# A change to a kernel

A Trainium2 kernel in raw Bass. Each change is traced through the code before it is run; then its result is given, and at the end why.

## The inputs

The reference program's inputs, by name, type and shape:

~~~text
x: float32 [3125, 256]
src: int32 [50000]
dst: int32 [50000]
edge_attr_16: float32 [50000, 16]
edge_type_3: int32 [50000]
node_type_6: int32 [3125]
L0_gnn_Wk: float32 [6, 256, 256]
L0_gnn_bk: float32 [6, 256]
L0_gnn_Wq: float32 [6, 256, 256]
L0_gnn_bq: float32 [6, 256]
L0_gnn_Wv: float32 [6, 256, 256]
L0_gnn_bv: float32 [6, 256]
L0_gnn_relation_pri: float32 [3, 8]
L0_gnn_Wa: float32 [3, 32, 32]
L0_gnn_Wm: float32 [3, 32, 32]
L0_gnn_ln_g: float32 [256]
L0_gnn_ln_b: float32 [256]
L0_mix_Wqkv: float32 [768, 256]
L0_mix_ln1_g: float32 [256]
L0_mix_ln1_b: float32 [256]
L0_mix_W1: float32 [256, 256]
L0_mix_b1: float32 [256]
L0_mix_W2: float32 [256, 256]
L0_mix_b2: float32 [256]
L0_mix_ln2_g: float32 [256]
L0_mix_ln2_b: float32 [256]
L0_ffn_attention_mask: float32 [8, 1, 1, 128]
L0_ffn_wr: float32 [256, 1]
L0_ffn_br: float32 [1]
L0_ffn_w1: float32 [256, 1024]
L0_ffn_b1: float32 [1024]
L0_ffn_w2: float32 [1024, 256]
L0_ffn_b2: float32 [256]
~~~

## The kernel

This version passes the check below. Parts that the changes do not touch are left out, as marked.

~~~python
from contextlib import ExitStack
import numpy as np
import concourse.bass as bass
import concourse.mybir as mybir
F32 = mybir.dt.float32
I32 = mybir.dt.int32
BF16 = mybir.dt.bfloat16
ALU = mybir.AluOpType
ACT = mybir.ActivationFunctionType
AX = mybir.AxisListType.X
ds = bass.ds
P = 128
N, D = 3125, 256
C = D // P
H, DK = 8, 32
NTY, ETY = 6, 3
TH = ETY * H
# ... lines 18 to 33 left out
KW = WN * ETY
NPASS = -(-N // (2 * WN))
ERAW = -(-ET // P)
UN, CG = 6, 3
HP = P // 2
SEARCH_AT = 6
SEARCH_STEPS = 4 + NT + 4
NU = -(-NG // UN)
NCK = -(-NG // CG)
RW = 2 * WN
CR = CG * RW
# ... lines 45 to 60 left out
def build(nc, a, out):
# ... lines 62 to 64 left out
    q_d = scratch("q_scratch", (NP + NS * P, ETY * D))
# ... lines 66 to 72 left out
    with ExitStack() as ctx:
        def sb(name, shape, dt=F32):
            return ctx.enter_context(nc.sbuf_tensor(name, shape, dt))
# ... lines 76 to 107 left out
        bd_m = sb("bd_m", [P, ETY, P])
# ... lines 109 to 115 left out
        mask3 = sb("mask3", [P, ET, ETY], BF16)
# ... lines 117 to 136 left out
        bd_a = big.take(C, ETY, HP)
# ... lines 138 to 214 left out
        tab_q = edge.take(2, ETY * D)
# ... lines 216 to 256 left out
        selT = edge.take(C, ETY, P)
# ... lines 258 to 272 left out
        stg = [big.take(C, ETY, UN * RW) for _ in range(2)]
        keep = big.take(2, UN // CG, D)
        fsp = big.take(C, ETY, NG)
# ... lines 276 to 299 left out
        psum = ctx.enter_context(nc.psum_tensor("ps", [P, 8 * 512], F32))
        ps = [psum[:, i * 512:(i + 1) * 512] for i in range(8)]
        hslot = [psum[:, i * 1024:(i + 1) * 1024] for i in range(2)]
# ... lines 303 to 350 left out
        def at_least(eng, event, count):
            if count > 0:
                eng.wait_ge(event, count)
        def halves(v):
            return v.rearrange("p (g k) -> p g k", k=2)
        def window_marks(c, dve, dist_t, in_t):
            c(dve.scalar_tensor_tensor(in_t, dist_t, 0.0, valid[:, :], ALU.is_ge, ALU.mult))
            c(dve.scalar_tensor_tensor(in_t, dist_t, float(WN), in_t, ALU.is_lt, ALU.mult))
            c(dve.scalar_tensor_tensor(dist_t, dist_t, float(ETY), typf[:, :], ALU.mult, ALU.add))
            c(dve.scalar_tensor_tensor(dist_t, dist_t, 1.0, in_t, ALU.add, ALU.mult))
            c(dve.tensor_scalar(keyb[:, :], dist_t, -1.0, None, ALU.add))
        def type_marks(c, dve, in_t, tmp):
            for t in range(ETY):
# ... lines 364 to 399 left out
        with nc.Block() as block:
            @block.sync
            def _(sp):
# ... lines 403 to 441 left out
                for g in range(P // DK):
                    sp.dma_start(bd_a[g * DK:(g + 1) * DK, 0, :, g % 2 * DK:(g % 2 + 1) * DK],
                                 a["gnn_WaT"].rearrange("t k d -> k t d")).then_inc(s_bd, 16)
                    sp.dma_start(bd_m[g * DK:(g + 1) * DK, :, g * DK:(g + 1) * DK],
# ... lines 446 to 456 left out
                for t in range(ETY):
# ... lines 458 to 481 left out
                sp.wait_ge(s_padst, 16 * (ETY + ERAW))
# ... lines 483 to 486 left out
            def _(pool):
                c = Chain(pool, pc)
                pool.memset(raw[:, 0:2, ERAW - 1, :], 0)
                pool.memset(raw[:, 2, ERAW - 1, :], ETY)
# ... lines 491 to 595 left out
            def _(act):
# ... lines 597 to 608 left out
                def front(t):
# ... lines 610 to 612 left out
                    act.activation(cols[:, :, t * P:(t + 1) * P], chunks(ps[t % 2][:, 0:D]), ACT.Copy).then_inc(cols_done, 1)
                front(0)
                for t in range(NT):
                    front(t + 1)
                    act.wait_ge(k_ps, t + 1)
                    at_least(act, exp_done, t - 1)
                    act.activation(kmin[:, t % 2, :], ps[2 + t % 2][:, 0:D], ACT.Relu, scale=-1.0).then_inc(min_done, 1)
                    at_least(act, kf_done, t - 1)
# ... lines 621 to 627 left out
                for ch in range(C):
                    ins = act.activation(state[:, ch, :], ps[5 + ch][:, 0:D + 1], ACT.Copy)
                ins.then_inc(s_state, 1)
                def turn_in(t):
# ... lines 632 to 635 left out
                    act.activation(xgT[:, t.k, :], ps[0][:, 0:D], ACT.Copy).then_inc(g_Tc, 1)
                def weights(t):
# ... lines 638 to 642 left out
                    act.activation(wq[:, t.k, :].rearrange("p (c o) -> p c o", c=C),
                                   wall[:, ds(ty, 1), :, 2 * D:3 * D].rearrange("p a c o -> p (a c) o"), ACT.Copy
                                   ).then_inc(g_w, 1)
                def q_out(t):
# ... lines 647 to 650 left out
                    for hf in range(2):
                        ins = act.activation(tab_q[:, t.k, :].rearrange("p (t c h n) -> p c t h n", c=C, h=2, n=HP)
                                             [:, :, :, hf, :],
                                             ps[3 + hf][:, 0:C * ETY * HP].rearrange("p (c t n) -> p c t n", c=C, t=ETY),
                                             ACT.Copy)
# ... lines 656 to 660 left out
                act.activation(stateT.rearrange("p c k -> p (c k)"), ps[4][:, :], ACT.Copy).then_inc(s_state, 1)
# ... lines 662 to 708 left out
            def _(pe):
# ... lines 710 to 716 left out
                def front(t):
# ... lines 718 to 720 left out
                    at_least(pe, cols_done, t - 1)
# ... lines 722 to 733 left out
                def turn_edges(j, turn):
                    pe.wait_ge(s_rawf, 1)
                    at_least(pe, s_edge, turn)
# ... lines 737 to 742 left out
                for t in range(NT):
# ... lines 744 to 746 left out
                    at_least(pe, kf_done, t - 1)
# ... lines 748 to 790 left out
                def by_type(t):
# ... lines 792 to 797 left out
                    for ch in range(C):
                        for hf in range(2):
                            r = slice(hf * HP, (hf + 1) * HP)
                            ins = pe.matmul(ps[3 + hf][:, ch * ETY * HP:(ch + 1) * ETY * HP], qT[r, t.k, ch * P:(ch + 1) * P],
# ... lines 802 to 905 left out
            def _(dve):
                c = Chain(dve, vc)
                dve.memset(bd_a, 0.0)
                dve.memset(bd_m[:, :, :], 0.0).then_inc(s_bdz, 1)
# ... lines 910 to 978 left out
                def bases():
# ... lines 980 to 984 left out
                    dve.tensor_scalar(base_q[:, :], base0, float(ETY), None, ALU.mult)
# ... lines 986 to 1012 left out
                def scaled_blocks():
# ... lines 1014 to 1019 left out
                    for ch in (1, 0):
                        for hf in range(2):
                            r = slice(hf * HP, (hf + 1) * HP)
                            h = 4 * ch + 2 * hf
                            c(dve.tensor_tensor(bd_a[r, ch, :, :].rearrange("p t (h d) -> p t h d", d=DK),
                                                bd_a[r, 0, :, :].rearrange("p t (h d) -> p t h d", d=DK),
                                                pri[r, :].rearrange("p (t h d) -> p t h d", t=ETY, d=1)
                                                [:, :, h:h + 2, :].to_broadcast([HP, ETY, 2, DK]), ALU.mult))
# ... lines 1028 to 1031 left out
                for t in range(NT):
                    at_least(dve, acc_done, t - 1)
# ... lines 1034 to 1207 left out
            qr_ps = [psum[:, (4 + 2 * u) * 512:(6 + 2 * u) * 512] for u in range(2)]
# ... lines 1209 to 1213 left out
            def _(sp):
                def q_window(g):
                    s, u = g % QRING, g // QRING
                    at_least(sp, qd, g - QRING + 1)
                    for hg in range(2):
                        at = sp.value_load(base_q[0:1, 2 * g + hg:2 * g + hg + 1], min_val=0, max_val=ETY * (NP - KW // ETY - 1))
                        sp.dma_start(qwin[64 * hg:64 * hg + 64, s, :], q_rows[ds(at, 64), :]).then_inc(qin[s], 16)
                def keys(b):
# ... lines 1222 to 1224 left out
                    at_least(sp, ab, 2 * (b - KRING) + 2)
# ... lines 1226 to 1250 left out
            def _(pool):
                def rows_of(g):
                    s = g % RING
                    at_least(pool, yd, g - RING + 1)
# ... lines 1255 to 1269 left out
                for ch in range(C):
                    v = selT[:, ch, :, :].rearrange("p t (g d) -> p t g d", d=DK)
                    c(pool.affine_select(out=v, in_=v, compare_op=ALU.not_equal, fill=1.0, base=-4 * ch,
                                         pattern=[[-H, ETY], [-1, 4], [0, DK]], channel_multiplier=1))
# ... lines 1274 to 1278 left out
                with pool.If(n > 1):
# ... lines 1280 to 1283 left out
                    with pool.Fori(0, NB) as b:
# ... lines 1285 to 1291 left out
                        for k in range(BT):
# ... lines 1293 to 1295 left out
                            pool.indirect_dma_start(fb_q[:, k, :], None, q_rows[0:N * ETY, :],
# ... lines 1297 to 1301 left out
            def _(act):
                def distances(g):
# ... lines 1304 to 1307 left out
                    at_least(act, oh, g)
                    act.activation(dist, keyr[:, b % KRING, g % 2, :], ACT.Abs, bias=iota_n[:, :]).then_inc(ab, 1)
                    at_least(act, qd, g - 1)
                    act.wait_ge(ab, g + 1)
                    act.activation(ohT[:, g % 2, :], dist, ACT.Relu, bias=ones[:, 0:1], scale=-1.0).then_inc(oh, 1)
                def onehots(g):
# ... lines 1314 to 1318 left out
                    at_least(act, oc, g)
# ... lines 1320 to 1324 left out
                    at_least(act, yd, g - RING + 1)
# ... lines 1326 to 1328 left out
                def exponentials(b):
# ... lines 1330 to 1332 left out
                    at_least(act, zz, b - 1)
                    at_least(act, ws, b - 1)
                    act.activation(ex[:, b % 2, :], s3[:, b % 2, 0:BT * TH], ACT.Exp).then_inc(exd, 1)
                def keep_rows(g):
# ... lines 1337 to 1342 left out
                    act.activation(rows_of_sums(g), sums_of(g), ACT.Copy).then_inc(ye, 1)
                def keep_sums(g):
# ... lines 1345 to 1347 left out
                    act.activation(ustore[:, g, :, :].rearrange("p c (g k) -> p c g k", g=2),
                                   sums_of(g).rearrange("p (c g k) -> p c g k", c=C, g=2)[:, :, :, 0:KW], ACT.Copy
# ... lines 1350 to 1379 left out
                act.activation(zsb[0:4 * TH, :], z_ps, ACT.Copy).then_inc(s_zk, 1)
# ... lines 1381 to 1392 left out
            def _(pe):
                def target_rows(g):
# ... lines 1395 to 1399 left out
                    at_least(pe, pr, g - 1)
# ... lines 1401 to 1406 left out
                def window_sums(g):
# ... lines 1408 to 1411 left out
                    at_least(pe, ue, g if g < NG - 3 else g - 1)
# ... lines 1413 to 1436 left out
                def turn_maxima(b):
# ... lines 1438 to 1440 left out
                    at_least(pe, mr, b)
                    pe.transpose(ps[1][:, 0:P], mx[:, b % 2, :], ident[:, :]).then_inc(mT, 1)
                def spread_maxima(b):
# ... lines 1444 to 1446 left out
                    at_least(pe, sbt, b)
# ... lines 1448 to 1509 left out
            def _(dve):
# ... lines 1511 to 1529 left out
                def mark(b):
# ... lines 1531 to 1533 left out
                    at_least(dve, exd, b - 1)
                    dve.tensor_tensor(s3[:, b % 2, 0:BT * TH].rearrange("p (k t h) -> p k t h", t=ETY, h=H),
                                      scr[:, b % 2, :].rearrange("p (k t h) -> p k t h", t=1, h=H).to_broadcast([P, BT, ETY, H]),
                                      mask3[:, BT * b:BT * (b + 1), :].rearrange("p k (t h) -> p k t h", h=1)
                                      .to_broadcast([P, BT, ETY, H]), ALU.add).then_inc(mk, 1)
                def maxima(b):
# ... lines 1540 to 1542 left out
                    at_least(dve, mT, b - 1)
# ... lines 1544 to 1557 left out
                def weights(b):
# ... lines 1559 to 1561 left out
                    dve.tensor_reduce(wgt[:, b % 2, :].rearrange("p (k h) -> p k h", h=H),
                                      ex[:, b % 2, :].rearrange("p (k t h) -> p k h t", t=ETY, h=H), AX, ALU.add
# ... lines 1564 to 1677 left out
                with dve.If(n > 1):
                    c1, c2, cw = Chain(dve, fb_v1), Chain(dve, fb_v2), Chain(dve, fb_f2)
                    dve.sem_inc(fb_c, 1)
                    c1(dve.tensor_scalar(fb_in, typf[:, :], float(ETY - 1), None, ALU.min))
                    c1(dve.scalar_tensor_tensor(fb_f, dstf[:, :], float(ETY), fb_in, ALU.mult, ALU.add))
# ... lines 1683 to 1694 left out
                    c1(dve.tensor_tensor(fb_s3.rearrange("p e (t h) -> p e t h", h=H),
                                         fb_s.rearrange("p e (t h) -> p e t h", t=1).to_broadcast([P, ET, ETY, H]),
                                         mask3[:, :, :].rearrange("p e (t h) -> p e t h", h=1).to_broadcast([P, ET, ETY, H]),
                                         ALU.add))
                    c1(dve.tensor_reduce(mx[:, 0, 0:TH], fb_s3.rearrange("p e j -> p j e"), AX, ALU.max))
                    dve.tensor_scalar(mx[:, 0, 0:TH], mx[:, 0, 0:TH], EMPTY, None, ALU.max).then_inc(fb_e, 1)
                    dve.wait_ge(fb_e, 2)
                    dve.tensor_reduce(fb_mT[0:TH, :], mT_ps, AX, ALU.max).then_inc(fb_e, 1)
                    dve.wait_ge(fb_f1, 1)
                    dve.tensor_tensor(fb_s3, fb_s3, mB_ps.rearrange("p (e j) -> p e j", e=1).to_broadcast([P, ET, TH]),
                                      ALU.subtract).then_inc(fb_f1, 1)
                    dve.wait_ge(fb_n, 1)
                    dve.tensor_reduce(fb_m, fb_s3.rearrange("p e j -> p j e"), AX, ALU.add).then_inc(fb_g, 1)
                    dve.tensor_reduce(fb_w, fb_s3.rearrange("p e (t h) -> p e h t", t=ETY), AX, ALU.add)
                    c1(dve.memset(zsb[:, :], 0.0))
                    dve.wait_ge(fb_o, 1)
                    dve.tensor_copy(zsb[0:TH, 0:1], ps[1][0:TH, 160:161])
                    dve.wait_ge(fb_e, 3)
                    dve.tensor_copy(mall[0:TH, :], fb_mT[0:TH, :].to_broadcast([TH, NB]))
                    dve.wait_ge(fb_v3, 1)
                    dve.tensor_copy(fb_iota, fb_acc.bitcast(I32).rearrange("p a b -> p (a b)")[:, 0:KW + 1])
                    dve.tensor_scalar(base_i[:, :], base_i[:, :], NP - WN, None, ALU.min)
                    c1(dve.memset(fb_off, 0.0))
                    c1(dve.memset(ustore, 0.0))
                    dve.sem_inc(fb_k, 1)
                    dve.sem_inc(fb_p, 1)
                    with dve.Fori(0, NPASS) as r:
                        for hg in range(2):
                            cw.turn(2 * r + hg, 9)
                            cw(dve.tensor_scalar(fb_f, dstf[:, :], fb_off, None, ALU.subtract))
                            window_marks(cw, dve, fb_f, fb_in)
                            cw(dve.tensor_scalar(fb_off, fb_off, float(WN), None, ALU.add))
                            cw(dve.memset(fb_acc, 0.0))
                            settle(dve)
                            with dve.Fori(0, NB) as b:
                                i = (2 * r + hg) * NB + b
                                dve.wait_ge(fb_h, 16 * (i + 1))
                                settle(dve)
                                dve.tensor_tensor(fb_oh, fb_iota.rearrange("p (k m) -> p k m", k=1).to_broadcast([P, BT, KW + 1]),
                                                  keyb[:, ds(b * BT, BT)].rearrange("p (k m) -> p k m", m=1)
                                                  .to_broadcast([P, BT, KW + 1]), ALU.is_equal)
                                v = fb_v.rearrange("p k (h d) -> p k h d", d=DK)
                                dve.tensor_tensor(v, v, fb_w[:, ds(b * BT, BT), :].rearrange("p k (h d) -> p k h d", d=1)
                                                  .to_broadcast([P, BT, H, DK]), ALU.mult).then_inc(fb_i, 1)
                                dve.wait_ge(fb_j, i + 1)
                                dve.wait_ge(fb_k, i + 1)
                                settle(dve)
                                dve.tensor_tensor(fb_acc, fb_acc, sum_ps[:, 0:C * 64].rearrange("p (c m) -> p c m", c=C),
                                                  ALU.add).then_inc(fb_k, 1)
                            dve.wait_ge(fb_k, (2 * r + hg + 1) * NB + 1)
                            settle(dve)
                            cw(dve.tensor_copy(
                                ustore[:, ds(r, 1), :, hg * KW:(hg + 1) * KW].rearrange("p a c k -> p (a c) k"),
                                fb_acc[:, :, 0:KW]))
                            settle(dve)
                    dve.wait_ge(fb_v3, 2)
                    first_index(c1)
                    float_bases(c1)
                    for step in range(SEARCH_STEPS):
                        search(c1, step, 2)
        new_stage()
        vc, pc = sem("vector_step"), sem("pool_step")
        s_mneg, s_fexp, s_fz, s_fac, s_fsp, s_fspc = (sem(n) for n in (
            "maxima_negated", "factors_exp", "totals_ps", "factors", "factors_ps", "factors_ready"))
        s_zrow, s_zst = sem("zero_row"), sem("zero_row_stored")
        sc_first, sc_second, ck_ps, ck_kept = (sem(n) for n in (
            "scaled_first", "scaled_second", "rows_ps", "rows_kept"))
        ck_st, mix_in = pair("rows_stored"), sem("mix_in")
        s_fw, s_head, s_tails = sem("ffn_weights_in"), pair("heads_in"), pair("tails_in")
        s_total, s_totalk, s_totalst = pair("totals_ps"), pair("totals_kept"), sem("totals_stored")
        ga_in, xn_in = ([sem(f"{n}{k}") for k in range(GR)] for n in ("agg_in", "xn_in"))
        ad, st3, v3, r3, g1, gs, st4, v4, r4, x3d, rwd, gt = (sem(n) for n in (
            "with_xn", "gnn_stats", "gnn_var", "gnn_rstd", "gained", "summed", "ffn_stats", "ffn_var", "ffn_rstd",
            "xf", "row", "gate"))
        x3_T, x3_Tc, h_ps, hd, y_in, y_ok, out_ok, out_st = (sem(n) for n in (
            "xf_turned", "xf_copied", "h_ps", "h", "y_ps", "y", "out", "out_stored"))
        s_const3, s_cnt, s_tot, s_eq, s_eqsum, vsel = (sem(n) for n in (
            "select_constants", "counted", "counts_summed", "equals_marked", "equals_summed", "select_step"))
        rows, cols = rows_c, cols_c
        def unit_groups(k):
# ... lines 1775 to 1780 stand in the diff
            n, g0 = unit_groups(k), k * UN
            return eng.tensor_tensor(stg[k % 2][:, ch, :, 0:n * RW].rearrange("p t (g m) -> p t g m", g=n),
                                     ustore[:, g0:g0 + n, ch, :].rearrange("p g (m t) -> p t g m", t=ETY),
                                     fsp[:, ch, :, g0:g0 + n].rearrange("p t (g m) -> p t g m", m=1)
                                     .to_broadcast([P, ETY, n, RW]), ALU.mult)
        def period(p):
            return range(max(0, GT * p - 1), min(NT, GT * p + GT - 1))
        def period_of(t):
            return (t + 1) // GT
        def place(t):
            return t - period(period_of(t))[0]
        def nodes_in(p):
            return min(N, (period(p)[-1] + 1) * P) - period(p)[0] * P
        def up_slot(p, q):
            return q + (p > 0) + sum(NQ + (len(period(r - 1)) if r > 1 else 0) for r in range(p))
        def y_slot(t):
            p = period_of(t)
            return place(t) + (NQ if p == 0 else up_slot(p + 1, NQ if p + 1 < NPER else 0))
        tiles_for = {up_slot(p, q): period(p)[-1] + 1 for p in range(NPER) for q in range(NQ)}
        def turned(slot):
            n = 1 + (TURNS[0] * (slot + 1) // TURNS[1] if slot >= NQ else 0)
            return min(NT, max(n, tiles_for.get(slot + 1, 0)))
        def normed_before(t):
            return GT - (-TURNS[0] * (y_slot(t) + 1) // TURNS[1])
        with nc.Block() as block:
            @block.sync
            def _(sp):
                sp.dma_start(rows[:, :, :], mix_d.rearrange("(t p) d -> p t d", p=P)).then_inc(mix_in, 16)
                def load_heads(part):
                    sp.dma_start(heads[0:HW, part, :],
                                 agg_d[1 + part * HW * WN:1 + (part + 1) * HW * WN, :].rearrange("(p s) d -> p s d", s=WN)[:, 0, :]
                                 ).then_inc(s_head[part], 16)
                sp.dma_start(fw1, a["L0_ffn_w1"].rearrange("(c p) f -> p c f", p=P)).then_inc(s_fw, 16)
                sp.dma_start(fw2, a["L0_ffn_w2"].rearrange("(j p) d -> p j d", p=P)).then_inc(s_fw, 16)
                sp.wait_ge(s_zrow, 1)
                sp.dma_start(agg_d[0:1, :], zrow[0:1, :]).then_inc(s_zst, 16)
                for k in range(NU):
                    sp.wait_ge(ck_kept, chunks_through(k))
                    ck0 = k * (UN // CG)
                    full = sum(1 for ck in range(ck0, chunks_through(k)) if chunk_groups(ck) == CG)
                    if full:
                        sp.dma_start(agg_d[1 + ck0 * CR:1 + (ck0 + full) * CR, :].rearrange("(c p) d -> p c d", p=CR),
                                     keep[0:CR, k % 2, 0:full, :]).then_inc(ck_st[k % 2], 16)
                    else:
                        n = chunk_groups(ck0) * RW
                        sp.dma_start(agg_d[1 + ck0 * CR:1 + ck0 * CR + n, :], keep[0:n, k % 2, 0, :]).then_inc(ck_st[k % 2], 16)
                    if k == HALF_AT + 2:
                        for i in range(2):
                            sp.wait_ge(ck_st[i], 16 * ((HALF_AT + 2 - i) // 2))
                        load_heads(0)
                for i in range(2):
                    sp.wait_ge(ck_st[i], 16 * ((NU + 1 - i) // 2))
                load_heads(1)
                def load_xn(t):
                    at_least(sp, ad, t - GR + 1)
                    sp.dma_start(xn[:, t % GR, :], xn_d[t * P:(t + 1) * P, :]).then_inc(xn_in[t % GR], 16)
                sp.wait_ge(sc_first, NU)
                sp.wait_ge(sc_second, NU)
                for t in range(GR):
                    load_xn(t)
                for m in range(2):
                    sp.wait_ge(s_totalk[m], 1)
                    sp.dma_start(agg_d[T_AT + m * HW:T_AT + (m + 1) * HW, :], total[0:HW, m, :]).then_inc(s_totalst, 16)
                sp.wait_ge(s_totalst, 32)
                for t in range(GR, NT):
                    load_xn(t)
                for t in range(NT):
                    n = P if t < NT - 1 else LAST
                    sp.wait_ge(out_ok, t + 1)
                    sp.dma_start(out[t * P:t * P + n, :], rows[0:n, t, :]).then_inc(out_st, 16)
                sp.wait_ge(out_st, 16 * NT)
            @block.gpsimd
            def _(pool):
                c = Chain(pool, pc)
                pool.wait_ge(s_zst, 16)
                for i in range(2):
                    pool.wait_ge(ck_st[i], 16 * ((HALF_AT + 2 - i) // 2))
                def load_tails(part):
                    pool.indirect_dma_start(tails[0:HW, part, :], None, agg_d[0:1 + (T_AT - 1 if part else (HALF_AT + 1) * UN * RW), :],
                                            bass.IndirectOffsetOnAxis(ap=tail_i[0:HW, part:part + 1], axis=0)
                                            ).then_inc(s_tails[part], 16)
                load_tails(0)
                pool.wait_ge(sc_first, NU)
                pool.wait_ge(sc_second, NU)
                pool.iota(digits_i, pattern=[[1, 15]], base=1, channel_multiplier=0)
                pool.memset(flip_i, -1)
                pool.memset(top_i, -2 ** 31)
                c(pool.memset(limit, -BIG))
                c(pool.memset(tri3, 1.0))
                c(pool.affine_select(out=tri3, in_=tri3, compare_op=ALU.is_ge, fill=0.0, base=-1,
                                     pattern=[[1, P]], channel_multiplier=-1))
                pool.affine_select(out=limit, in_=limit, compare_op=ALU.is_ge, fill=BIG, base=LAST - 1,
                                   pattern=[[0, 1]], channel_multiplier=-1).then_inc(s_const3, 1)
                for i in range(2):
                    pool.wait_ge(ck_st[i], 16 * ((NU + 1 - i) // 2))
                load_tails(1)
                def gather(t):
                    if t >= NT:
                        return
                    at_least(pool, g1, t - GR + 1)
                    pool.indirect_dma_start(ga[:, t % GR, :], None, agg_d[0:AR, :],
                                            bass.IndirectOffsetOnAxis(ap=node_i3[:, t:t + 1], axis=0)
                                            ).then_inc(ga_in[t % GR], 16)
                def root(t, ready, mv, rs, done):
                    if not 0 <= t < NT:
                        return
                    pool.wait_ge(ready, t + 1)
                    pool.tensor_scalar(rs[:, t % 3, 1:2], mv[:, t % 3, 1:2], EPS_LN, None, ALU.add).then_inc(done, 1)
                    pool.wait_ge(done, 2 * t + 1)
                    pool.tensor_tensor(rs[:, t % 3, 0:1], rs[:, t % 3, 1:2], nhalf[:, 0:1], ALU.pow).then_inc(done, 1)
                pool.wait_ge(s_totalst, 32)
                for t in range(3):
                    gather(t)
                root(0, v3, mv3, rs3, r3)
                root(1, v3, mv3, rs3, r3)
                gather(3)
                root(0, v4, mv4, rs4, r4)
                gather(4)
                root(2, v3, mv3, rs3, r3)
                for t in range(1, NT, 2):
                    if t > 1:
                        root(t, v3, mv3, rs3, r3)
                        root(t + 1, v3, mv3, rs3, r3)
                    root(t, v4, mv4, rs4, r4)
                    root(t + 1, v4, mv4, rs4, r4)
                    gather(t + 4)
                    gather(t + 5)
            @block.scalar
            def _(act):
                act.wait_ge(s_mneg, 1)
                act.activation(fexp[0:TH, :], mall[0:TH, :], ACT.Exp, bias=mneg[0:TH, :]).then_inc(s_fexp, 1)
                for ch in range(C):
                    act.wait_ge(s_fsp, ch + 1)
                    act.activation(fsp[:, ch, :, :].rearrange("p t (b u) -> p (t b) u", u=2),
                                   ps[1 + ch][:, 0:ETY * NB].rearrange("p (a u) -> p a u", u=1).to_broadcast([P, ETY * NB, 2]),
                                   ACT.Copy).then_inc(s_fspc, 1)
                for ck in range(NCK):
# ... lines 1918 to 1924 stand in the diff
                    act.wait_ge(x3_T, t + 1)
                    act.activation(cols[:, :, t * P:(t + 1) * P], chunks(ps[6 + t % 2][:, 0:D]), ACT.Copy).then_inc(x3_Tc, 1)
                def puts(first, last):
                    for t in range(first, last):
                        put(t)
                    return max(first, last)
                def gelu(p, q):
                    w = nodes_in(p)
                    at_least(act, y_in, period(p - 1)[0] if p else 0)
                    act.wait_ge(h_ps, p * NQ + q + 1)
                    for j in range(FS):
                        f = q * FS + j
                        ins = act.activation(fh[:, p % 2, f, 0:w], hslot[q % 2][:, j * GT * P:j * GT * P + w],
                                             ACT.Gelu_apprx_tanh, bias=fb1[:, f:f + 1])
                    ins.then_inc(hd, 1)
                n = puts(0, 1)
                for p in range(NPER + 1):
                    if p == 1:
                        n = puts(n, turned(y_slot(0)))
                    if p < NPER:
                        for q in range(NQ):
                            gelu(p, q)
                            n = puts(n, turned(up_slot(p, q)))
                    if p > 1:
                        for t in period(p - 1):
                            n = puts(n, turned(y_slot(t)))
            @block.tensor
            def _(pe):
                pe.matmul(ps[0][0:TH, 0:NB], sel96[0:4 * TH, :], zsb[0:4 * TH, :], start=True, stop=True).then_inc(s_fz, 1)
                pe.wait_ge(s_fac, 1)
                for ch in range(C):
                    for t in range(ETY):
                        ins = pe.matmul(ps[1 + ch][:, t * NB:(t + 1) * NB], selT[0:TH, ch, t, :], fac[0:TH, :],
                                        start=True, stop=True)
# ... lines 1959 to 1970 stand in the diff
                    for m in range(2):
                        pe.matmul(ps[m][0:HW, 0:D], same_h[part][:, m * HW:(m + 1) * HW], heads[0:HW, part, :],
                                  start=(part == 0), stop=False)
                    pe.wait_ge(s_tails[part], 16)
                    for m in range(2):
                        ins = pe.matmul(ps[m][0:HW, 0:D], same_t[part][:, m * HW:(m + 1) * HW], tails[0:HW, part, :],
                                        start=False, stop=(part == 1))
                        if part == 1:
                            ins.then_inc(s_total[m], 1)
                def turn(t):
                    pe.wait_ge(x3d, t + 1)
                    at_least(pe, x3_Tc, t - 1)
                    for ch in range(C):
                        ins = pe.transpose(ps[6 + t % 2][:, ch * P:(ch + 1) * P], x3[:, t % XR, ch * P:(ch + 1) * P], ident[:, :])
                    ins.then_inc(x3_T, 1)
                def turns(first, last):
                    for t in range(first, last):
                        turn(t)
                    return max(first, last)
                def up(p, q):
                    w = nodes_in(p)
                    at = period(p)[0] * P
                    pe.wait_ge(x3_Tc, period(p)[-1] + 1)
                    at_least(pe, hd, p * NQ + q - 1)
                    for j in range(FS):
                        f = q * FS + j
                        for ch in range(C):
                            ins = pe.matmul(hslot[q % 2][:, j * GT * P:j * GT * P + w], fw1[:, ch, f * P:(f + 1) * P],
                                            cols[:, ch, at:at + w], start=(ch == 0), stop=(ch == C - 1))
                    ins.then_inc(h_ps, 1)
                def down(t):
                    p, at = period_of(t), place(t) * P
                    pe.wait_ge(hd, (p + 1) * NQ)
                    at_least(pe, y_ok, t - 1)
                    m = P if t < NT - 1 else LAST
                    for f in range(FJ):
                        ins = pe.matmul(ps[4 + t % 2][0:m, 0:D], fh[:, p % 2, f, at:at + m], fw2[:, f, :],
                                        start=(f == 0), stop=(f == FJ - 1))
                    ins.then_inc(y_in, 1)
                def count(slot):
                    r = slot - COUNT_AT
                    if 0 <= r < ROUNDS:
                        pe.wait_ge(x3_Tc, NT)
                        pe.wait_ge(s_cnt, r + 1)
                        pe.matmul(ps[7][:, 0:15], ones[:, :], counts, start=True, stop=True).then_inc(s_tot, 1)
                    elif r == ROUNDS:
                        pe.wait_ge(s_eq, 1)
                        pe.matmul(ps[7][:, 0:2 * NT], ones[:, :], marks.rearrange("p a t -> p (a t)"), start=True, stop=True)
                        pe.matmul(ps[7][:, 64:64 + NT], tri3, marks[:, 0, :], start=True, stop=True).then_inc(s_eqsum, 1)
                pe.wait_ge(s_fw, 32)
                n = turns(0, 1)
                for p in range(NPER + 1):
                    if p == 1:
                        down(0)
                        n = turns(n, turned(y_slot(0)))
                    if p < NPER:
                        for q in range(NQ):
                            up(p, q)
                            n = turns(n, turned(up_slot(p, q)))
                            count(up_slot(p, q))
                    if p > 1:
                        for t in period(p - 1):
                            down(t)
                            n = turns(n, turned(y_slot(t)))
                            count(y_slot(t))
            @block.vector
            def _(dve):
                c = Chain(dve, vc)
                c(dve.tensor_reduce(mneg[0:TH, :], mall[0:TH, :], AX, ALU.max))
                dve.tensor_scalar(mneg[0:TH, :], mneg[0:TH, :], -1.0, None, ALU.mult).then_inc(s_mneg, 1)
                dve.memset(zrow, 0.0).then_inc(s_zrow, 1)
                dve.wait_ge(s_fexp, 1)
                dve.wait_ge(s_fz, 1)
                c(dve.tensor_tensor(fz[0:TH, :], ps[0][0:TH, 0:NB], fexp[0:TH, :], ALU.mult))
                c(dve.tensor_reduce(ftot[0:TH, 0:1], fz[0:TH, :], AX, ALU.add))
                c(dve.tensor_scalar(ftot[0:TH, 0:1], ftot[0:TH, 0:1], 1.0e-30, None, ALU.max))
                c(dve.reciprocal(ftot[0:TH, 1:2], ftot[0:TH, 0:1]))
                dve.tensor_scalar(fac[0:TH, :], fexp[0:TH, :], ftot[0:TH, 1:2], None, ALU.mult).then_inc(s_fac, 1)
                for k in range(NU):
                    at_least(dve, ck_ps, chunks_through(k - 2) if k > 1 else 0)
# ... lines 2051 to 2070 left out
                def gnn_var(i):
                    dve.wait_ge(st3, i + 1)
                    at_least(dve, r3, 2 * (i - 2))
                    dve.bn_aggr(mv3[:, i % 3, :], sm3[:, i % 3, :]).then_inc(v3, 1)
                def gained(i):
                    dve.wait_ge(v3, i + 1)
                    at_least(dve, rwd, i - 2)
# ... lines 2078 to 2087 left out
                def ffn_var(i):
                    dve.wait_ge(st4, i + 1)
                    at_least(dve, r4, 2 * (i - 2))
                    dve.bn_aggr(mv4[:, i % 3, :], sm4[:, i % 3, :]).then_inc(v4, 1)
                def normed(i):
                    dve.wait_ge(r4, 2 * i + 2)
                    dve.wait_ge(v4, i + 1)
                    at_least(dve, x3_T, i - XR + 1)
                    at_least(dve, gt, i - XR + 1)
# ... lines 2097 to 2101 left out
                def gate(i):
                    at_least(dve, gt, i)
# ... lines 2104 to 2256 left out
~~~

## The check

Each version is built for the chip and then run in the instruction-level simulator with its race detector on. The run must end, and the outputs must be finite and agree with the reference within bounds. A version can fail by a data race, a semaphore race, a deadlock, NaN or inf, wrong values, a read of memory that it has not written, or a refusal by the build. The simulator fills memory that was never written with NaN and refuses most reads of bytes that still belong to an earlier tile.

## Change 1, to the kernel above

~~~diff
--- before.py
+++ after.py
@@ -1775,6 +1775,9 @@
             return min(UN, NG - k * UN)
         def chunk_groups(ck):
             return min(CG, NG - ck * CG)
+        def chunk_ps(ck):
+            b = 2 + 2 * ((ck + 1) % 3)
+            return psum[:, b * 512:(b + 2) * 512].rearrange("p (h m) -> p h m", h=2)
         def chunks_through(k):
             return min(NCK, (k + 1) * (UN // CG))
         def scale(eng, k, ch):
@@ -1918,7 +1921,9 @@
                     k, n = ck // (UN // CG), chunk_groups(ck) * RW
                     act.wait_ge(ck_ps, ck + 1)
                     at_least(act, ck_st[k % 2], 16 * (k // 2))
-                    act.activation(keep[0:n, k % 2, ck % (UN // CG), :], ps[4 + ck % 4][0:n, 0:D], ACT.Copy).then_inc(ck_kept, 1)
+                    act.activation(keep[0:n, k % 2, ck % (UN // CG), :].rearrange("p (c h m) -> p h c m", c=C, h=2),
+                                   chunk_ps(ck)[0:n, :, 0:C * HP].rearrange("p h (c m) -> p h c m", c=C), ACT.Copy
+                                   ).then_inc(ck_kept, 1)
                 act.wait_ge(s_total[0], 1)
                 act.activation(total[0:HW, 0, :], ps[0][0:HW, 0:D], ACT.Copy).then_inc(s_totalk[0], 1)
                 def put(t):
@@ -1959,12 +1964,14 @@
                     ins.then_inc(s_fsp, 1)
                 for ck in range(NCK):
                     k, n, at = ck // (UN // CG), chunk_groups(ck) * RW, ck % (UN // CG) * CR
-                    at_least(pe, ck_kept, ck - 3)
+                    at_least(pe, ck_kept, ck - 2)
                     for ch, scaled in enumerate((sc_first, sc_second)):
                         pe.wait_ge(scaled, k + 1)
                         for t in range(ETY):
-                            ins = pe.matmul(ps[4 + ck % 4][0:n, ch * P:(ch + 1) * P], stg[k % 2][:, ch, t, at:at + n],
-                                            bd_m[:, t, :], start=(t == 0), stop=(t == ETY - 1))
+                            for hf in range(2):
+                                r = slice(hf * HP, (hf + 1) * HP)
+                                ins = pe.matmul(chunk_ps(ck)[0:n, hf, ch * HP:(ch + 1) * HP], stg[k % 2][r, ch, t, at:at + n],
+                                                bd_m[r, t, hf * HP:(hf + 1) * HP], start=(t == 0), stop=(t == ETY - 1))
                     ins.then_inc(ck_ps, 1)
                 for part in range(2):
                     pe.wait_ge(s_head[part], 16)
~~~

### Trace

1. The diff, hunk by hunk.
   - A new helper `chunk_ps(ck)` gives a two-bank view of `psum`, `[P, 2, 512]`, starting at bank `2 + 2*((ck+1) % 3)`.
   - On ACT, the copy into `keep` reads `chunk_ps(ck)` instead of `ps[4 + ck % 4]`, with both sides permuted to `p h c m`. It still increments `ck_kept` by 1.
   - On PE, the reuse wait goes from `ck - 3` to `ck - 2` on `ck_kept`. Each K=128 matmul becomes two K=64 matmuls over the row slices `r`, into bank half `hf`. `ck_ps` is still incremented once per chunk.

2. Sizes. `fb_acc` is added to `sum_ps[:, 0:C * 64]`, and `fb_iota` spans `KW + 1` columns. That fits `KW` = 63, so `WN` = 21, `RW` = 42, `CR` = 126. `N` = 3125 then gives `NPASS` = 75. If `NG` is 75, `NCK` = 25 and `NU` = 13. The argument below does not depend on these exact counts.

3. Bank numbers of `chunk_ps`.
   - ck=0: (1%3)=1, banks 4 and 5.
   - ck=1: 2, banks 6 and 7.
   - ck=2: 0, banks 2 and 3.
   - ck=3: banks 4 and 5 again.
   - ck=12: 13%3=1, banks 4 and 5.
   - ck=24: 25%3=1, banks 4 and 5.
   
   The largest end is (6+2)*512 = 4096, exactly the width of `psum`.

4. Does the shorter ring have the right wait? Chunk ck overwrites the pair of ck-3. ACT has finished ck-3 once `ck_kept` is ck-2. The line is `at_least(pe, ck_kept, ck - 2)`: ck=3 waits for 1, ck=12 for 10, ck=24 for 22. The first three trips do not wait and use three different pairs. Exact.

5. Is the split product the same number? `bd_m` is set to zero whole, then filled by `bd_m[g * DK:(g + 1) * DK, :, g * DK:(g + 1) * DK]`, so its four 32x32 blocks lie on the diagonal. Columns 0-63 are nonzero only in rows 0-63, and columns 64-127 only in rows 64-127. The new operand `bd_m[r, t, hf * HP:(hf + 1) * HP]` takes exactly the 64x64 diagonal block, its two off-diagonal 32x32 zeros included. Dropped terms were all products with zero. `scaled_blocks` multiplies `bd_a`, not `bd_m`.

6. Operand legality. The stationary is `stg[k % 2][r, ch, t, at:at + n]`, [64, n] with n at most 126; the moving operand is [64, 64]; the output is [n, 64]. Both SBUF operands start at partition 0 or both at 64, which are permitted tile rows, and the output starts at partition 0. Each output is 256 bytes in one bank.

7. Could the two row tiles collide in PSUM? The Trainium skill (PSUM) says that different row tiles must not access one bank at the same time, with error or silently wrong sums. Here hf=0 writes bank b and hf=1 writes bank b+1. Since b is always even, upper rows always use odd banks and lower rows even ones, across neighbouring chunks too. No two row tiles of this loop share a bank.

8. Accumulation flags. In bank b the order is ch=0, t=0,1,2 (start at t=0) and then ch=1, t=0,1,2. The hf=1 matmuls between them go to bank b+1. The ch=1 start clears the bank's bits after the ch=0 group has finished; it leaves the data alone, and nothing adds to ch=0 afterwards. No two groups are open in one bank at once.

9. Completion signal. `ins` ends as ch=1, t=2, hf=1. Does its increment cover the hf=0 matmul just before it, on another row tile? The Trainium skill (TensorE) says concurrent matmuls complete in program order, so an increment on the last is enough. `ck_ps` stays at one per chunk, so ACT's `ck + 1` and DVE's `chunks_through(k - 2)` keep their meaning. The `stg` buffer is released only after both halves have read it.

10. ACT copy, element by element. Destination `(c h m)` with c=2, h=2 has m=64; its element (h, c, m) is column c*128 + h*64 + m. The source element is bank half h, column c*64 + m. PE wrote channel ch, half hf at columns `ch * HP` of half hf, which corresponds to output columns ch*128 + hf*64. They agree, e.g. c=1, h=0, m=5: source bank b column 69, destination 133. Both views are [n, 2, 2, 64]. The source spans two banks in one instruction, which the Trainium skill (Advanced details) allows on trn2. All of bank b and b+1 columns 0-127, partitions 0..n-1, were written.

11. Banks 2 and 3 are new to this loop. Who used bank 2 just before? `ps[1 + ch]` with ch=1 holds the factor matmuls, and ACT reads it into `fsp[:, 1]`. Chunk 2 is the first to write bank 2 and has no `ck_kept` wait. Can it overtake that read? PE at ck=0, ch=1 has waited `sc_second` at 1, and that scaling multiplies by `fsp[:, ch, ...]` for ch=1, the output of the very ACT copy. The wait between `s_fspc` and the scaling is in lines left out; the SBUF read needs it regardless of banks. Through it, ACT's read of bank 2 ends before chunk 0's second half, hence before chunk 2.
    
    Bank 3 has no other writer among the stage's printed PE instructions before `up`. Earlier stages end at a Block: PE here begins by reading `zsb` with no wait, although ACT wrote it in the Block before, so the Block boundary already has to order the engines.

12. Later users of banks 2-7. `turn` writes banks 6 and 7, `up` with q odd writes `hslot[1]` = banks 2 and 3, `down` writes 4 and 5, and `count` writes 7. All come after PE's `pe.wait_ge(s_head[part], 16)` with part=1. SP issues `load_heads(1)` after all `ck_st` counts, and each store follows `ck_kept` for its chunks. So every ACT read of the ring precedes them. The totals matmuls use banks 0 and 1, outside the ring.

13. Deadlock: does PE's tighter wait close a cycle? PE at ck waits for ACT at ck-3; ACT at ck-3 waits for `ck_ps` of ck-2 and for `ck_st[k % 2]` stores of unit k-2, which SP issues after earlier `ck_kept` counts. Every edge points to an earlier chunk, so there is no cycle. `part` 0's heads are loaded by SP independently of PE's position.

14. Weighing. The riskiest new access is chunk 2's unguarded write of bank 2 against ACT's factor copy; it is closed by `pe.wait_ge(scaled, k + 1)` at chunk 0 for `sc_second`. Row-tile sharing of a bank is closed by the even/odd split of `chunk_ps`. The ring count, column permutation and zero blocks all come out exact. The forecast is a pass.

Verdict before the run: it passes the check (chance of passing: 92 in 100).

### Result

The version passed the check. It also gave the right result on a Trainium2 chip.

## Why change 1 passed

A near version failed with a data race:

~~~text
PsumBankConflict: PSUM bank conflict (core 0): PE WRITE(ps) and the earlier Activation READ(ps) both use PSUM bank 2, partitions 0-31, and nothing orders them: the earlier instruction is Activation instruction #1328 and engine PE is only synchronized with Activation instructions through #1327.
Prior Instruction I-17938 : ACT Activation wait:S[s2_factors_ps]>=2 out=[dt.float32@big_set+33134:[[36984, 128], [1, 294]]] in=[dt.float32@ps_set+1024:[[4096, 128], [1, 147], [0, 2]], 0, 1, 0] func=ActivationFunctionType.Copy  update:S[s2_factors_ready]++1
[cut]
~~~

From that version to this one:

~~~diff
--- before.py
+++ after.py
@@ -1777,5 +1777,5 @@
             return min(CG, NG - ck * CG)
         def chunk_ps(ck):
-            b = 2 + 2 * (ck % 3)
+            b = 2 + 2 * ((ck + 1) % 3)
             return psum[:, b * 512:(b + 2) * 512].rearrange("p (h m) -> p h m", h=2)
         def chunks_through(k):
~~~

Chunks 0 to 2 write with no `ck_kept` wait, so the rotation decides which bank meets the factor copies first. ACT copies `ps[1 + ch]` into `fsp`, the ch=1 copy from bank 2.

The near version has `b = 2 + 2 * (ck % 3)`, which puts chunk 0 on banks 2 and 3. Its ch=0, hf=0 matmuls write bank 2 after waiting only for `sc_first`. The message names ACT I-17938, the copy that waits `s2_factors_ps` >= 2 and reads at `ps_set+1024`, which is bank 2. It says that PE is synchronized with ACT only through #1327, one instruction before that copy. The PE instruction is not named in the printed part; it is likely chunk 0's first matmul.

With `b = 2 + 2 * ((ck + 1) % 3)` chunk 0 uses banks 4 and 5, chunk 1 banks 6 and 7, and bank 2 comes at chunk 2. By then `pe.wait_ge(scaled, k + 1)` has passed for `sc_second` in chunk 0. That scaling reads `fsp[:, ch, :, g0:g0 + n]`, the output of the ch=1 copy; its own wait is in lines left out.

The rule, from the message and the Trainium skill's PSUM page: two engines on one bank and the same partitions need an order between them.

The trace in hindsight. The forecast was right. Step 11 decided it; its link from `s_fspc` to the scaling rests on left-out lines.

Step 2, "If `NG` is 75, `NCK` = 25 and `NU` = 13", starts from a false count: the message's 147 and 294 give `NB` 49 and `NG` 98, so `NCK` is 33 and `NU` 17. The message does not give `WN`; `KW` = 63 remains the value that fits the 64-wide sums, and with it step 6's "n at most 126". `NG` need not equal `NPASS`. The last chunk is 32, on banks 2 and 3, waiting for 30.

Step 13, "part 0's heads are loaded by SP independently of PE's position", is false: SP first waits on `ck_kept`, which needs PE. PE waits for the heads only after its chunk loop, so no cycle follows.

The run settles the doubts about bank order and deadlock.

To carry over. When a rotating set of PSUM banks takes in a bank that another engine has just been reading, find the first trip that writes that bank and check that a wait passed before it covers that read; the starting offset of the rotation can decide this.
